# GroupNorm softmax attention, rotary linear attention and a low-band MLP on images

A Trainium2 kernel in raw Bass, and a series of changes to it. Each change is traced through the code, then its result is given.

The kernel takes eight images through group normalisation, softmax attention and a projection, then layer normalisation, a rotary linear attention with a three-tap depthwise term, and a GELU MLP on a half-resolution band. Each engine has its own instruction stream: a prologue, a `first` body, a `Fori` over the middle images, a `last` body and an epilogue. A body walks 64 slots in which image `i` passes through softmax attention, image `i - 1` through the post tiles, and part of image `i + 1` is prepared. TensorE fills two alternating `work` banks, ScalarE and VectorE empty them, GPSIMD scales the values, takes reciprocal roots and rotates q, and the sync engine moves data by DMA. Buffers are reused from image to image, and semaphore counts that grow by a fixed amount per image order the uses.

## The inputs

The reference program's inputs, by name, type and shape:

~~~text
x: float32 [8, 256, 32, 32]
L0_conv_gn_w: float32 [256]
L0_conv_gn_b: float32 [256]
L0_conv_w_qkv: float32 [768, 256]
L0_conv_b_qkv: float32 [768]
L0_conv_w_proj: float32 [256, 256]
L0_conv_b_proj: float32 [256]
L1_attn_Wqk: float32 [256, 512]
L1_attn_bqk: float32 [512]
L1_attn_lepe_w: float32 [256, 1, 3]
L1_attn_lepe_b: float32 [256]
L1_ffn_fc1_w: float32 [1024, 256]
L1_ffn_fc1_b: float32 [1024]
L1_ffn_fc2_w: float32 [128, 1024]
L1_ffn_fc2_b: float32 [128]
~~~

## The kernel

This version passes the check below. Parts that the changes do not touch are left out, as marked.

~~~python
from contextlib import ExitStack
import numpy as np
import concourse.bass as bass
from concourse import mybir
F32 = mybir.dt.float32
F32R = mybir.dt.float32r
ALU = mybir.AluOpType
ACT = mybir.ActivationFunctionType
AX_X = mybir.AxisListType.X
P = 128
B, C, L = 8, 256, 1024
NC = C // P
NG = 2
HG, D = 4, 32
NB = L // P
HALF = 512
HID = 1024
LL = C // 2
GN_SIZE = 8
UNITS = NG * NB * HG
PHASE = NB * HG
DMA = 16
CONSTS = {}
# ... lines 24 to 30 left out
CONST_W = _at
PARAMS = {}
# ... lines 33 to 37 left out
PARAM_W = _at
POST_AT = {
# ... lines 40 to 51 left out
ELU_AT = {17: 0, 18: 1, 19: 2, 20: 3, 27: 4, 28: 5, 29: 6, 30: 7}
# ... lines 53 to 56 left out
AHEAD = {"gn": 1, "pq0": 1, "pk0": 1, "pv0": 1, "pq1": 0, "pk1": 0, "pv1": 0}
def tiles_of(post, pre1, pre0):
    out = []
    for s in range(UNITS):
        for on, at in ((post, POST_AT), (pre1, PRE1_AT), (pre0, PRE0_AT)):
            if on:
                out += at.get(s, [])
    return out
STEADY = tiles_of(True, True, True)
BANK = {tile: n % 2 for n, tile in enumerate(STEADY)}
LISTS = {"prologue": [("w1", 0), ("w1", 1)] + [t for ts in PRE0_AT.values() for t in ts],
         "first": tiles_of(False, True, True), "steady": STEADY,
         "last": tiles_of(True, True, False), "epilogue": tiles_of(True, False, False)}
BEFORE = {"first": "prologue", "steady": "steady", "last": "steady", "epilogue": "last"}
BANK[("w1", 0)], BANK[("w1", 1)] = 0, 1
def tile_before(kind, tile):
    here = LISTS[kind]
    same = [t for t in here[:here.index(tile)] if BANK[t] == BANK[tile]]
    if same:
        return same[-1], 0
    if kind == "prologue":
        return None, 0
    return [t for t in LISTS[BEFORE[kind]] if BANK[t] == BANK[tile]][-1], 1
# ... lines 80 to 82 left out
def build(nc, x, wqkv_t, wproj_t, wqk, fc1_t, fc2_t, params, consts, out):
    with ExitStack() as ctx:
        def sb(name, shape, dt=F32):
            return ctx.enter_context(nc.sbuf_tensor(name, shape, dt))
        def sem(name):
            return ctx.enter_context(nc.semaphore(name))
# ... lines 89 to 145 left out
        ps_s = [ctx.enter_context(nc.psum_tensor(f"ps_s{n}", [P, L], F32)) for n in range(2)]
        ps_o = ctx.enter_context(nc.psum_tensor("ps_o", [P, L], F32))
        work = [ctx.enter_context(nc.psum_tensor(f"work{n}", [P, HALF], F32)) for n in range(2)]
        def bank(tile):
            return work[BANK[tile]]
        def const(name):
            return con[:, CONSTS[name][0]:CONSTS[name][1]]
        def param(name, n=None):
            a, b = PARAMS[name]
            return par[:, a:b] if n is None else par[:, a + n:a + n + 1]
# ... lines 156 to 213 left out
        LOADS = 7 * DMA
        READ = {
# ... lines 216 to 230 left out
        def image_of(i, tile):
            return i + AHEAD.get(tile[0], -1)
        block = ctx.enter_context(nc.Block())
        def bodies(eng, prologue, body, epilogue):
            prologue()
            body("first", 0, False, True)
            with eng.Fori(1, B - 1) as i:
                body("steady", i, True, True)
            body("last", B - 1, True, False)
            epilogue()
        @block.sync
        def _(sp):
            def load_image(b):
                if isinstance(b, int) and b == 0:
                    pass
                else:
                    sp.wait_ge(made["pv1"], 2 * b)
                sp.dma_start(xg[:, :, :], x_v[b]).then_inc(x_in, DMA)
            def load_residual(b):
                if not (isinstance(b, int) and b == 0):
                    sp.wait_ge(stored, NC * DMA * b)
                sp.dma_start(x1[:, :, :], x_v[b]).then_inc(xres_in, DMA)
            def stack_q(b, g):
                sp.wait_ge(lo_done, 8 * b + 4 * g + 2)
                for h in range(HG):
                    for row, part in enumerate((hi, hi, lo, lo)):
                        sp.dma_start(q_st[g][D * row:D * row + D, h, :].bitcast(F32),
                                     part[D * h:D * h + D, :].bitcast(F32)).then_inc(q_stacked, DMA)
            def stack_k(b, g, half, done_units=None):
                if half == 0:
                    sp.wait_ge(lo_done, 8 * b + 4 * g + 4)
                elif done_units is not None:
                    sp.wait_ge(scores_ready, done_units)
                cols = slice(half * HALF, half * HALF + HALF)
                signal = k_stacked_b if half else k_stacked_a
                for h in range(HG):
                    for row, part in enumerate((hi, lo, hi, lo)):
                        sp.dma_start(k_st[D * row:D * row + D, h, cols].bitcast(F32),
                                     part[D * h:D * h + D, cols].bitcast(F32)).then_inc(signal, DMA)
            def store(b, c):
                sp.wait_ge(out_done, 2 * b + c + 1)
                sp.dma_start(out_v[b][:, c], x1[:, c, :]).then_inc(stored, DMA)
            def prologue():
                load_image(0)
                for dst, src in ((con[:, :], consts), (par[:, :], params), (w_qkv[:, :, :], wqkv_t),
                                 (fc1_nat, fc1_t), (w_qk[:, :, :], wqk), (w_proj[:, :, :], wproj_t),
                                 (w2[:, :, :], fc2_t)):
                    sp.dma_start(dst, src).then_inc(weights_in, DMA)
                stack_q(0, 0)
                stack_k(0, 0, 0)
                stack_k(0, 0, 1)
# ... lines 282 to 296 left out
            def epilogue():
                for c in range(NC):
                    store(B - 1, c)
                sp.wait_ge(stored, NC * DMA * B)
            bodies(sp, prologue, body, epilogue)
        @block.tensor
        def _(pe):
            def claim(kind, i, tile):
                before, earlier = tile_before(kind, tile)
                if before is None:
                    return
                signal, per_image, after = READ[before[0]]
                pe.wait_ge(signal, per_image * image_of(i - earlier, before) + after(before[1]))
            def scores(i, s):
# ... lines 311 to 314 left out
                if s % PHASE == PHASE // 2:
                    pe.wait_ge(k_stacked_b, 16 * DMA * (2 * i + g + 1))
                if s >= 2 or not (isinstance(i, int) and i == 0):
                    pe.wait_ge(probs_ready, UNITS * i + s - 1)
                for half in range(2):
# ... lines 320 to 323 left out
            def weigh_values(i, g, j):
                n = 2 * NB * i + NB * g + j
                pe.wait_ge(v_scaled_ready, n + 1)
                if j == 0 and not (isinstance(i, int) and i == 0 and g == 0):
                    pe.wait_ge(att_done, 4 * i + 2 * g)
                for half in range(2):
                    cols = slice(half * HALF, half * HALF + HALF)
                    for h in range(HG):
                        mm = pe.matmul(ps_o[D * h:D * h + D, cols], v_scaled[:, j % 2, D * h:D * h + D],
                                       probs[:, j % 2, h, cols], start=(j == 0), stop=(j == NB - 1))
                mm.then_inc(pv_done, 1)
            def project_heads(kind, i, tile):
                name, half = tile
                g = int(name[2])
                col = (0 if name[1] == "q" else C) + P * g
                b = image_of(i, tile)
                pe.wait_ge(gn_done, NC * (b + 1))
                for c in range(NC):
                    mm = pe.matmul(bank(tile)[:, :], w_qkv[:, c, col:col + P],
                                   xg[:, c, half * HALF:half * HALF + HALF], start=(c == 0), stop=(c == NC - 1))
                mm.then_inc(made[name], 1)
            def project_values(kind, i, tile):
                name, part = tile
                col = 2 * C + P * int(name[2])
                pe.wait_ge(gn_done, NC * (image_of(i, tile) + 1))
                for n in range(4):
                    nb = 4 * part + n
                    for c in range(NC):
                        mm = pe.matmul(bank(tile)[:, P * n:P * n + P], xg[:, c, P * nb:P * nb + P],
                                       w_qkv[:, c, col:col + P], start=(c == 0), stop=(c == NC - 1))
                mm.then_inc(made[name], 1)
            def group_means(kind, i, tile):
                pe.wait_ge(gn_step, 10 * image_of(i, tile) + 4)
                pe.matmul(bank(tile)[:, 0:2 * NC], const("gn_mean"),
                          gn_mom[:, :, :].rearrange("p c t -> p (c t)"), start=True, stop=True)\
                  .then_inc(made["gn"], 1)
            def to_tokens(tile, src, wait):
                for n in range(2):
                    for c in range(NC):
                        nb = 2 * tile[1] + n
                        mm = pe.transpose(bank(tile)[:, C * n + P * c:C * n + P * c + P],
                                          src[:, c, P * nb:P * nb + P], const("ident"))
                mm.then_inc(made[tile[0]], 1)
            def to_channels(tile, src):
                c, half = tile[1] % 2, tile[1] // 2
                for n in range(4):
                    mm = pe.transpose(bank(tile)[:, P * n:P * n + P],
                                      src[:, 4 * half + n, P * c:P * c + P], const("ident"))
                mm.then_inc(made[tile[0]], 1)
            def post_tile(kind, i, tile):
                name, n = tile
                b = image_of(i, tile)
                ps = bank(tile)
                if name == "proj":
                    c, half = n % 2, n // 2
# ... lines 379 to 389 left out
                elif name in ("k", "q"):
                    g, half = (n % 2, n // 2) if name == "k" else (n // 2, n % 2)
                    pe.wait_ge(ln_ch_done, 4 * b + 2 * half + 2)
                    col = (C if name == "k" else 0) + P * g
                    for c in range(NC):
                        mm = pe.matmul(ps[:, :], w_qk[:, c, col:col + P],
# ... lines 396 to 398 left out
                elif name == "kT":
                    g, half = n // 2, n % 2
                    pe.wait_ge(elu_done, 8 * b + 2 * half + g + 1)
                    for t in range(4):
                        nb = 4 * half + t
                        mm = pe.transpose(ps[:, P * t:P * t + P], qk_ch[:, g, P * nb:P * nb + P], const("ident"))
                    mm.then_inc(made[name], 1)
                elif name == "kv":
                    pe.wait_ge(krot_done, 4 * b + 2 * n + 2)
                    for r, at in ((1, P), (0, 0)):
                        for nb in range(NB):
                            mm = pe.matmul(ps[:, at:at + P], rot_tok[:, r, nb, :], tok[:, nb, P * n:P * n + P],
                                           start=(nb == 0), stop=(r == 1 and nb == NB - 1))
                    mm.then_inc(kv_half, 1)
                elif name == "kv2":
                    pe.wait_ge(kvc_done, 2 * b + n + 1)
                    pe.matmul(ps[:, 0:P], const("rot"), kv_c[:, n, :], start=True, stop=True)\
                      .then_inc(made[name], 1)
                elif name == "den":
# ... lines 418 to 425 left out
                elif name == "out":
# ... lines 427 to 429 left out
                    for t in range(4):
                        nb = 4 * half + t
                        for r, kv in enumerate((kv_c, kv_s)):
                            mm = pe.matmul(ps[:, P * t:P * t + P], rot_ch[:, r, P * nb:P * nb + P], kv[:, g, :],
                                           start=(r == 0), stop=(r == 1))
                    mm.then_inc(made[name], 1)
                elif name == "uT":
                    pe.wait_ge(lepe_step, 6 * (b + 1))
                    to_tokens(tile, x1, None)
                elif name == "ll":
                    pe.wait_ge(csum_done, 4 * (b + 1))
                    for nb in range(NB):
                        mm = pe.matmul(ps[:, 64 * nb:64 * nb + 64], csum[:, nb, :], const("pair_rows"),
                                       start=True, stop=True)
                    mm.then_inc(made[name], 1)
# ... lines 445 to 456 left out
                elif name == "up":
                    pe.wait_ge(band_done, b + 1)
                    pe.matmul(ps[:, :], const("spread")[:, P * n:P * n + P], band[:, :], start=True, stop=True)\
                      .then_inc(made[name], 1)
            def kv_rotate(i, n):
                b = i - 1
                pe.wait_ge(kvb_done, 2 * b + n + 1)
                pe.matmul(bank(("kv", n))[:, 0:P], const("rot_t"), kv_b[:, n, :], start=False, stop=True)\
                  .then_inc(made["kv"], 1)
            def post_slot(kind, i, s):
                if s in (23, 27):
                    kv_rotate(i, (s - 23) // 4)
                for tile in POST_AT.get(s, []):
                    claim(kind, i, tile)
                    post_tile(kind, i, tile)
            def pre_tile(kind, i, tile):
                claim(kind, i, tile)
                {"g": group_means, "q": project_heads, "k": project_heads,
                 "v": project_values}[tile[0][0 if tile[0] == "gn" else 1]](kind, i, tile)
            def prologue():
                pe.wait_ge(weights_in, LOADS)
                for half in range(2):
                    for c in range(NC):
                        mm = pe.matmul(work[half][:, :], const("interp")[:, LL * c:LL * c + LL],
                                       fc1_nat[:, c, half * HALF:half * HALF + HALF],
                                       start=(c == 0), stop=(c == NC - 1))
# ... lines 483 to 488 left out
            def body(kind, i, post, ahead):
                for s in range(UNITS):
# ... lines 491 to 496 left out
                    for tile in PRE1_AT.get(s, []):
                        pre_tile(kind, i, tile)
                    for tile in PRE0_AT.get(s, []) if ahead else []:
                        pre_tile(kind, i, tile)
                    if s % HG == 2:
# ... lines 502 to 506 left out
            def epilogue():
                weigh_values(B - 1, NG - 1, NB - 1)
                for s in range(UNITS):
                    post_slot("epilogue", B, s)
            bodies(pe, prologue, body, epilogue)
        @block.scalar
        def _(act):
            def exponentials(i, s):
                j, h = s % PHASE // HG, s % HG
                if s >= 2 * HG or not (isinstance(i, int) and i == 0):
                    act.wait_ge(pv_done, 2 * NB * i + s // HG - 1)
                act.wait_ge(max_ready, UNITS * i + s + 1)
                act.activation(probs[:, j % 2, h, :], ps_s[s % 2][:, :], ACT.Exp, bias=negmax[:, s % 4:s % 4 + 1],
                               accum_out=sums[:, j % 2, h:h + 1]).then_inc(probs_ready, 1)
            def copy_attention(i, g):
                act.wait_ge(pv_done, 2 * NB * i + NB * (g + 1))
                if not (isinstance(i, int) and i == 0):
                    act.wait_ge(made["proj"], 4 * i)
                for half in range(2):
                    cols = slice(half * HALF, half * HALF + HALF)
                    act.copy(att[:, g, cols], ps_o[:, cols]).then_inc(att_done, 1)
            def gn_apply(b, c):
                act.wait_ge(gn_step, 10 * b + 10)
                act.activation(xg[:, c, :], xg[:, c, :], ACT.Identity, bias=gn_sh[:, c:c + 1],
                               scale=gn_a[:, c:c + 1]).then_inc(gn_done, 1)
            def lepe_bias(b, c):
                act.wait_ge(made["x1T"], 4 * (b + 1))
                act.activation(x1[:, c, :], x1[:, c, :], ACT.Identity, bias=param("lepe_b", c)).then_inc(u_bias, 1)
            def high_part(i, tile):
                name, half = tile
                g, b = int(name[2]), image_of(i, tile)
                is_k = name[1] == "k"
                done = 2 * b + g
                if not (isinstance(done, int) and done == 0) or is_k:
                    if is_k:
                        act.wait_ge(q_stacked, 16 * DMA * (done + 1))
                    else:
                        act.wait_ge(k_stacked_b, 16 * DMA * done)
                act.wait_ge(made[name], 2 * b + half + 1)
                act.activation(hi[:, half * HALF:half * HALF + HALF], bank(tile)[:, :], ACT.Identity,
                               bias=param("bk" if is_k else "bq", g)).then_inc(hi_done, 1)
            def post_tile(i, tile):
                name, n = tile
                b = image_of(i, tile)
                ps = bank(tile)
                if name == "lnT":
                    c, half = n % 2, n // 2
                    act.wait_ge(made[name], 4 * b + n + 1)
                    act.copy(ln_ch[:, c, 1 + half * HALF:1 + half * HALF + HALF], ps[:, :])\
                       .then_inc(ln_ch_done, 1)
                elif name in ("k", "q"):
                    g = n % 2 if name == "k" else n // 2
                    col = (NG if name == "k" else 0) + g
                    m = (0 if name == "k" else 4) + n
                    if m >= 2:
                        act.wait_ge(elu_done, 8 * b + m - 1)
                    act.wait_ge(made[name], 4 * b + n + 1)
                    act.activation(elu_x[:, n % 2, :], ps[:, :], ACT.Identity, bias=param("bqk", col))\
                       .then_inc(elu_x_done, 1)
                elif name == "ll":
                    act.wait_ge(made[name], b + 1)
                    act.copy(band[:, :], ps[:, :]).then_inc(ll_done, 1)
                elif name == "fc1":
                    act.wait_ge(made[name], 8 * b + n + 1)
                    act.activation(hid[:, n, :], ps[:, :], ACT.Gelu, bias=param("b1", n)).then_inc(gelu_done, 1)
                elif name == "rT":
                    c, half = n % 2, n // 2
                    act.wait_ge(made[name], 4 * b + n + 1)
                    act.copy(x1[:, c, half * HALF:half * HALF + HALF], ps[:, :]).then_inc(r_ch_done, 1)
            def elu_exp(b, m):
                act.wait_ge(elu_m_done, 8 * b + m + 1)
                act.activation(elu_e[:, m % 2, :], elu_e[:, m % 2, :], ACT.Exp).then_inc(exp_done, 1)
            def post_slot(i, s):
                if s in ELU_AT:
                    elu_exp(i - 1, ELU_AT[s])
                for tile in POST_AT.get(s, []):
                    post_tile(i, tile)
                if s in (20, 21):
                    lepe_bias(i - 1, s - 20)
                if s in (22, 26):
                    n = (s - 22) // 4
                    act.wait_ge(kv_half, 2 * (i - 1) + n + 1)
                    act.copy(kv_b[:, n, :], bank(("kv", n))[:, P:2 * P]).then_inc(kvb_done, 1)
            def pre_slot(i, at, s):
                for tile in at.get(s, []):
                    if tile[0][1] in "qk":
                        high_part(i, tile)
            def prologue():
                act.wait_ge(weights_ready, 1)
                for s in range(UNITS):
                    if s in (40, 41):
                        gn_apply(0, s - 40)
                    pre_slot(-1, PRE0_AT, s)
            def body(kind, i, post, ahead):
                for s in range(UNITS):
                    exponentials(i, s)
                    if s == 3 and kind != "first":
                        copy_attention(i - 1, 1)
                    if s == PHASE + 3:
                        copy_attention(i, 0)
# ... lines 607 to 613 left out
            def epilogue():
                copy_attention(B - 1, 1)
                for s in range(UNITS):
                    post_slot(B, s)
            bodies(act, prologue, body, epilogue)
        @block.vector
        def _(dve):
            def carry_wait():
                dve.memset(wait_carrier[:, :], 0.0)
            def maximum(i, s):
                dve.wait_ge(scores_ready, UNITS * i + s + 1)
                dve.tensor_reduce(negmax[:, s % 4:s % 4 + 1], ps_s[s % 2][:, :], AX_X, ALU.max, negate=True)\
                   .then_inc(max_ready, 1)
            def invert_sums(i, g, j):
                n = NB * g + j
                dve.wait_ge(probs_ready, UNITS * i + HG * (n + 1))
                dve.reciprocal(rsums[:, j % 2, :], sums[:, j % 2, :]).then_inc(rsums_ready, 1)
            def gn_statistics(b, c):
                dve.wait_ge(x_in, DMA * (b + 1))
                for half in range(2):
                    st = dve.bn_stats(gn_stats[:, c, half, :], xg[:, c, half * HALF:half * HALF + HALF])
                if c == NC - 1:
                    st.then_inc(gn_step, 1)
            def gn_moments(b):
                dve.wait_ge(gn_step, 10 * b + 1)
                carry_wait()
                for c in range(NC):
                    ag = dve.bn_aggr(gn_mom[:, c, :], gn_stats[:, c, :, :].rearrange("p a s -> p (a s)"))
                ag.then_inc(gn_step, 1)
                dve.wait_ge(gn_step, 10 * b + 2)
                dve.tensor_tensor(gn_sq[:, :], gn_mom[:, :, 0], gn_mom[:, :, 0], ALU.mult).then_inc(gn_step, 1)
                dve.wait_ge(gn_step, 10 * b + 3)
                dve.tensor_tensor(gn_mom[:, :, 1], gn_mom[:, :, 1], gn_sq[:, :], ALU.add).then_inc(gn_step, 1)
            def gn_variance(b):
                dve.wait_ge(made["gn"], b + 1)
                dve.tensor_copy(gn_grp[:, :, :].rearrange("p c t -> p (c t)"), bank(("gn", 0))[:, 0:2 * NC])\
                   .then_inc(gn_step, 1)
                dve.wait_ge(gn_step, 10 * b + 5)
                dve.tensor_tensor(gn_sq[:, :], gn_grp[:, :, 0], gn_grp[:, :, 0], ALU.mult).then_inc(gn_step, 1)
                dve.wait_ge(gn_step, 10 * b + 6)
                dve.scalar_tensor_tensor(out=gn_var[:, :], in0=gn_grp[:, :, 1], scalar=1e-5, in1=gn_sq[:, :],
                                         op0=ALU.add, op1=ALU.subtract).then_inc(gn_step, 1)
            def gn_affine(b):
                dve.wait_ge(gn_rsqrt, b + 1)
                dve.tensor_tensor(gn_a[:, :], gn_rs[:, :], param("gn_w"), ALU.mult).then_inc(gn_step, 1)
                dve.wait_ge(gn_step, 10 * b + 8)
                dve.tensor_tensor(gn_ma[:, :], gn_grp[:, :, 0], gn_a[:, :], ALU.mult).then_inc(gn_step, 1)
                dve.wait_ge(gn_step, 10 * b + 9)
                dve.tensor_tensor(gn_sh[:, :], param("gn_b"), gn_ma[:, :], ALU.subtract).then_inc(gn_step, 1)
            def low_part(i, tile):
                name, half = tile
                g, b = int(name[2]), image_of(i, tile)
                is_k = name[1] == "k"
                dve.wait_ge(hi_done, 8 * b + 4 * g + (2 if is_k else 0) + half + 1)
                cols = slice(half * HALF, half * HALF + HALF)
                dve.scalar_tensor_tensor(out=lo[:, cols], in0=bank(tile)[:, :],
                                         scalar=param("bk" if is_k else "bq", g),
                                         in1=hi[:, cols].bitcast(F32), op0=ALU.add, op1=ALU.subtract)\
                   .then_inc(lo_done, 1)
            def values(i, tile):
                name, part = tile
                g, b = int(name[2]), image_of(i, tile)
                if not (isinstance(b, int) and b == 0):
                    dve.wait_ge(v_scaled_ready, 2 * NB * (b - 1) + NB * (g + 1))
                dve.wait_ge(made[name], 2 * b + part + 1)
                bias = param("bv")[:, P * g:P * g + P].rearrange("p (o c) -> p o c", o=1)
                dve.tensor_tensor(v_tok[g][:, 4 * part:4 * part + 4, :],
                                  bank(tile)[:, :].rearrange("p (n c) -> p n c", n=4),
                                  bias.to_broadcast([P, 4, P]), ALU.add).then_inc(v_done, 1)
            def ln_statistics(b, n, src, step):
                for t in range(2):
                    st = dve.bn_stats(ln_st[:, t, :], src(t))
                st.then_inc(step, 1)
                dve.wait_ge(step, 12 * b + 3 * n + 1)
                carry_wait()
                for t in range(2):
                    ag = dve.bn_aggr(ln_mv[:, n, t, :], ln_st[:, t, :])
                ag.then_inc(step, 1)
                dve.wait_ge(step, 12 * b + 3 * n + 2)
                dve.tensor_scalar(ln_var[:, n, :], ln_mv[:, n, :, 1], 1e-5, None, ALU.add).then_inc(step, 1)
            def ln_normalise(b, n, src, rsqrt, done):
                dve.wait_ge(rsqrt, 4 * b + n + 1)
                for t in range(2):
                    nm = dve.tensor_scalar(tok[:, 2 * n + t, :], src(t), ln_mv[:, n, t, 0:1],
                                           ln_rs[:, n, t:t + 1], ALU.subtract, ALU.mult)
                nm.then_inc(done, 1)
            def x1_tokens(n):
                return lambda t: bank(("x1T", n))[:, C * t:C * t + C]
            def t2_tokens(n):
                return lambda t: t2[:, 2 * n + t, :]
            def four_heads(ap):
                return ap.rearrange("p (n h d) -> p n h d", n=4, h=HG)
            def post_tile(i, tile):
                name, n = tile
                b = image_of(i, tile)
                ps = bank(tile)
                if name == "proj":
                    c, half = n % 2, n // 2
# ... lines 712 to 719 left out
                elif name in ("k", "q"):
                    dve.wait_ge(elu_x_done, 8 * b + (4 if name == "q" else 0) + n + 1)
                    dve.tensor_scalar(elu_e[:, n % 2, :], elu_x[:, n % 2, :], 0.0, None, ALU.min)\
                       .then_inc(elu_m_done, 1)
                elif name == "kT":
# ... lines 725 to 728 left out
                    for r, table in enumerate(("cos_tok", "sin_tok")):
                        tab = const(table)[:, 4 * D * half:4 * D * half + 4 * D]\
                            .rearrange("p (n o d) -> p n o d", n=4, o=1).to_broadcast([P, 4, HG, D])
                        dst = rot_tok[:, r, 4 * half:4 * half + 4, :].rearrange("p n (h d) -> p n h d", h=HG)
                        mu = dve.tensor_tensor(dst, four_heads(ps[:, :]), tab, ALU.mult)
                    mu.then_inc(krot_done, 1)
                elif name == "kv2":
# ... lines 736 to 743 left out
                elif name == "out":
# ... lines 745 to 748 left out
                    dst = t2[:, 4 * half:4 * half + 4, P * g:P * g + P].rearrange("p n (h d) -> p n h d", h=HG)
                    dve.tensor_tensor(dst, four_heads(ps[:, :]), z.to_broadcast([P, 4, HG, D]), ALU.mult)\
                       .then_inc(attn_done, 1)
                elif name == "uT":
                    dve.wait_ge(attn_done, 4 * (b + 1))
                    dve.wait_ge(made[name], 4 * b + n + 1)
                    both = t2[:, 2 * n:2 * n + 2, :]
                    dve.tensor_tensor(both, ps[:, :].rearrange("p (n c) -> p n c", n=2), both, ALU.add)\
                       .then_inc(t2_done, 1)
                    dve.wait_ge(t2_done, 4 * b + n + 1)
                    ln_statistics(b, n, t2_tokens(n), ln2_step)
                elif name == "fc2":
                    dve.wait_ge(made[name], b + 1)
                    dve.scalar_tensor_tensor(out=band[:, :], in0=ps[:, :], scalar=param("b2"), in1=band[:, :],
                                             op0=ALU.add, op1=ALU.subtract).then_inc(band_done, 1)
                elif name == "up":
                    dve.wait_ge(r_ch_done, 4 * (b + 1))
                    dve.wait_ge(made[name], 2 * b + n + 1)
                    pairs = x1[:, n, :].rearrange("p (m t) -> p m t", t=2)
                    up = ps[:, :].rearrange("p (m o) -> p m o", o=1).to_broadcast([P, HALF, 2])
                    dve.tensor_tensor(pairs, up, pairs, ALU.add).then_inc(out_done, 1)
            def elu(b, m):
                is_q, n = m // 4, m % 4
                g, half = (n // 2, n % 2) if is_q else (n % 2, n // 2)
                if m == 4:
                    dve.wait_ge(made["kT"], 4 * (b + 1))
                dve.wait_ge(exp_done, 8 * b + m + 1)
                dve.scalar_tensor_tensor(out=qk_ch[:, g, half * HALF:half * HALF + HALF],
                                         in0=elu_x[:, m % 2, :], scalar=1.0, in1=elu_e[:, m % 2, :],
                                         op0=ALU.add, op1=ALU.max,
                                         accum_out=None if is_q else ksum[:, n:n + 1]).then_inc(elu_done, 1)
            def lepe(b, c, tap):
                if c == 0 and tap == 0:
                    dve.wait_ge(edges_zero, 2)
                    dve.wait_ge(ln_ch_done, 4 * (b + 1))
                dve.wait_ge(u_bias, 2 * b + c + 1)
                if tap > 0:
                    dve.wait_ge(lepe_step, 6 * b + 3 * c + tap)
                dve.scalar_tensor_tensor(out=x1[:, c, :], in0=ln_ch[:, c, tap:tap + L],
                                         scalar=param("lepe_w", 3 * c + tap), in1=x1[:, c, :],
                                         op0=ALU.mult, op1=ALU.add).then_inc(lepe_step, 1)
            LEPE_AT = {28: (0, 0), 30: (0, 1), 32: (0, 2), 35: (1, 0), 36: (1, 1), 37: (1, 2)}
            def post_slot(i, s):
                b = i - 1
                if s in (9, 10, 11, 12):
                    ln_normalise(b, s - 9, x1_tokens(s - 9), ln1_rsqrt, ln1_done)
                if s in (41, 42, 43, 44):
                    ln_normalise(b, s - 41, t2_tokens(s - 41), ln2_rsqrt, ln2_done)
                if s in ELU_AT:
                    elu(b, ELU_AT[s])
                if s in (23, 27):
                    n = (s - 23) // 4
                    dve.wait_ge(made["kv"], 2 * b + n + 1)
                    dve.tensor_tensor(kv_c[:, n, :], bank(("kv", n))[:, 0:P], const("head_mask"), ALU.mult)\
                       .then_inc(kvc_done, 1)
                for tile in POST_AT.get(s, []):
                    post_tile(i, tile)
                if s == 20:
                    dve.wait_ge(elu_done, 8 * b + 4)
                    dve.tensor_tensor(ksum_g[:, :], ksum[:, 0:NG], ksum[:, NG:2 * NG], ALU.add).then_inc(ksum_done, 1)
                    dve.wait_ge(ksum_done, b + 1)
                    for g in range(NG):
                        dve.tensor_scalar(kmean[:, g, :], const("head_mean"), ksum_g[:, g:g + 1], None, ALU.mult)\
                           .then_inc(kmean_done, 1)
                if s in LEPE_AT:
                    lepe(b, *LEPE_AT[s])
            def pre_slot(i, at, s):
                for tile in at.get(s, []):
                    if tile[0] == "gn":
                        gn_variance(image_of(i, tile))
                    elif tile[0][1] in "qk":
                        low_part(i, tile)
                    else:
                        values(i, tile)
            def prologue():
                dve.wait_ge(weights_in, LOADS)
                for c in range(NC):
                    dve.tensor_scalar(w_qkv[:, c, 0:C], w_qkv[:, c, 0:C], float(D) ** -0.5, None, ALU.mult)
                dve.tensor_scalar(param("bq"), param("bq"), float(D) ** -0.5, None, ALU.mult).then_inc(weights_ready, 1)
                for half in range(2):
                    dve.wait_ge(made["w1"], half + 1)
                    dve.tensor_copy(w1[:, half * HALF:half * HALF + HALF], work[half][:, :])\
                       .then_inc(weights_ready, 1)
                gn_statistics(0, 0)
                gn_statistics(0, 1)
                gn_moments(0)
                for s in range(UNITS):
                    pre_slot(-1, PRE0_AT, s)
                    if s == 39:
                        gn_affine(0)
            def body(kind, i, post, ahead):
                for s in range(UNITS):
                    maximum(i, s)
                    if s % HG == 0:
                        n = s // HG - 1
                        if n >= 0:
                            invert_sums(i, n // NB, n % NB)
                        elif kind != "first":
                            invert_sums(i - 1, NG - 1, NB - 1)
                    if post:
                        post_slot(i, s)
                    pre_slot(i, PRE1_AT, s)
                    if ahead:
                        if s in (33, 34):
                            gn_statistics(i + 1, s - 33)
                        if s == 35:
                            gn_moments(i + 1)
                        pre_slot(i, PRE0_AT, s)
                        if s == 39:
                            gn_affine(i + 1)
            def epilogue():
                invert_sums(B - 1, NG - 1, NB - 1)
                for s in range(UNITS):
                    post_slot(B, s)
            bodies(dve, prologue, body, epilogue)
        @block.gpsimd
        def _(pool):
            def scale_values(i, g, j):
                n = 2 * NB * i + NB * g + j
                pool.wait_ge(v_done, 4 * i + 2 * g + 2)
                if j >= 2 or not (isinstance(i, int) and i == 0 and g == 0):
                    pool.wait_ge(pv_done, n - 1)
                pool.wait_ge(rsums_ready, n + 1)
                r = rsums[:, j % 2, :].rearrange("p (h o) -> p h o", o=1)
                pool.tensor_tensor(v_scaled[:, j % 2, :].rearrange("p (h d) -> p h d", h=HG),
                                   v_tok[g][:, j, :].rearrange("p (h d) -> p h d", h=HG),
                                   r.to_broadcast([P, HG, D]), ALU.mult).then_inc(v_scaled_ready, 1)
            def gn_rsqrt_of(b):
                pool.wait_ge(gn_step, 10 * b + 7)
                pool.tensor_tensor(gn_rs[:, :], gn_var[:, :], const("minus_half")[:, 0:NC], ALU.pow)\
                    .then_inc(gn_rsqrt, 1)
            def rsqrt(step, b, n, done):
                pool.wait_ge(step, 12 * b + 3 * n + 3)
                pool.tensor_tensor(ln_rs[:, n, :], ln_var[:, n, :], const("minus_half")[:, 0:2], ALU.pow)\
                    .then_inc(done, 1)
            def rotate_q(b, n):
                g, half = n // 2, n % 2
                cols = slice(half * HALF, half * HALF + HALF)
                if n == 0:
                    pool.wait_ge(kv_half, 2 * (b + 1))
                if n == 2:
                    pool.wait_ge(made["out"], 4 * b + 2)
                pool.wait_ge(elu_done, 8 * b + 4 + n + 1)
                for r, table in enumerate(("cos_ch", "sin_ch")):
                    mu = pool.tensor_tensor(rot_ch[:, r, cols], qk_ch[:, g, cols], const(table)[:, cols], ALU.mult)
                mu.then_inc(qrot_done, 1)
            def after_norm(b, n):
                rows = slice(2 * n, 2 * n + 2)
                pool.wait_ge(ln2_done, 4 * b + n + 1)
                pool.tensor_tensor(t2[:, rows, :], t2[:, rows, :], tok[:, rows, :], ALU.add).then_inc(r_done, 1)
                pool.tensor_tensor(csum[:, rows, :], tok[:, rows, 0:C:2], tok[:, rows, 1:C:2], ALU.add)\
                    .then_inc(csum_done, 1)
            ROTATE_AT = {28: 0, 29: 1, 35: 2, 36: 3}
            def post_slot(i, s):
                b = i - 1
                if s in (8, 9, 10, 11):
                    rsqrt(ln1_step, b, s - 8, ln1_rsqrt)
                if s in ROTATE_AT:
                    rotate_q(b, ROTATE_AT[s])
                if s in (40, 41, 42, 43):
                    rsqrt(ln2_step, b, s - 40, ln2_rsqrt)
                if s in (41, 42, 43, 44):
                    after_norm(b, s - 41)
            def prologue():
                for col in (0, L + 1):
                    pool.memset(ln_ch[:, :, col:col + 1], 0.0).then_inc(edges_zero, 1)
                pool.wait_ge(weights_in, LOADS)
                gn_rsqrt_of(0)
# ... lines 917 to 929 left out
            def epilogue():
                scale_values(B - 1, NG - 1, NB - 1)
                for s in range(UNITS):
                    post_slot(B, s)
            bodies(pool, prologue, body, epilogue)
def constants():
# ... lines 936 to 944 left out
    con["rot_t"][:] = rot.T
    con["head_mask"][:] = (p[:, None] // D == p[None, :] // D) / L
    con["head_mean"][:] = (p[:, None] // D == np.arange(HG)[None, :]) / L
    con["pair_rows"][:] = 0.5 * (p[:, None] // 2 == np.arange(P // 2)[None, :])
# ... lines 949 to 960 left out
    for name, table in (("cos", np.cos(emb)), ("sin", np.sin(emb))):
        con[name + "_tok"][:] = table.reshape(NB, P, D).transpose(1, 0, 2).reshape(P, NB * D)
        con[name + "_ch"][:] = np.tile(table.T, (HG, 1))
    return np.ascontiguousarray(np.concatenate([con[n] for n in CONSTS], axis=1))
def kernel(x, L0_conv_gn_w, L0_conv_gn_b, L0_conv_w_qkv, L0_conv_b_qkv, L0_conv_w_proj, L0_conv_b_proj,
# ... lines 966 to 969 left out
    def halves(a):
        a = np.asarray(a)
        return np.ascontiguousarray(a.reshape(-1, P, a.shape[-1]).transpose(1, 0, 2))
    def columns(a):
        return np.asarray(a).reshape(-1, P).T
# ... lines 975 to 990 left out
    args = [nc.dram_tensor("in_" + n, a.shape, mybir.dt.from_np(a.dtype), kind="ExternalInput").ap()
            for n, a in arrays.items()]
    args.append(nc.dram_tensor("out_x", (B, C, 32, 32), F32, kind="ExternalOutput").ap())
# ... lines 994 to 997 left out
~~~

## The check

Each version is built for the chip and then run in the instruction-level simulator with its race detector on. The run must end, and the outputs must be finite and agree with the reference within bounds. A version can fail by a data race (a PSUM bank conflict among them), a semaphore race, a deadlock, NaN or inf, wrong values, a read of memory that it has not written, or a refusal by the build. The simulator fills memory that was never written with NaN and refuses most reads of bytes that still belong to an earlier tile.

## Change 1, to the kernel above

~~~diff
--- before.py
+++ after.py
@@ -558,7 +558,9 @@
                     g = n % 2 if name == "k" else n // 2
                     col = (NG if name == "k" else 0) + g
                     m = (0 if name == "k" else 4) + n
-                    if m >= 2:
+                    if m < 2:
+                        act.wait_ge(made["ll"], b)
+                    else:
                         act.wait_ge(elu_done, 8 * b + m - 1)
                     act.wait_ge(made[name], 4 * b + n + 1)
                     act.activation(elu_x[:, n % 2, :], ps[:, :], ACT.Identity, bias=param("bqk", col))\
~~~

In the k and q branch of ScalarE's `post_tile`, the change adds a wait for `made["ll"]` to reach `b` when `m < 2` and keeps the `elu_done` wait otherwise. Two things are to be checked: whether `made["ll"]` can reach `b` without any later ScalarE work, and whether `elu` has finished reading the previous image's `elu_x` before `post_tile` overwrites it.

`made["ll"]` grows by one per image: TensorE's ll branch increments it on the last of its eight matmuls, behind `pe.wait_ge(csum_done, 4 * (b + 1))`. `image_of` gives every post tile image `i - 1`, so one pass earlier ScalarE ran its own ll branch for image `b - 1`. There it stood at `act.wait_ge(made[name], b + 1)`, which for that image is the count `b`. The new wait asks for a count ScalarE has already seen, and for image 0 it asks for zero. No later ScalarE work is needed.

`elu` reads `elu_x[:, m % 2, :]` in the instruction that increments `elu_done`, eight times per image. GPSIMD's `rotate_q` with `n` = 3, at slot 36, waits for all eight. Behind it, at slots 41 to 44, `after_norm` brings `csum_done` to `4 * b` for image `b - 1`, which that image's ll matmuls await. So all eight reads are complete before `m` = 0 and 1 overwrite `elu_x`; larger `m` keep `elu_done` at `8 * b + m - 1`, the reader two places back.

Verdict: it passes the check.

Result: the version passed the check.

## Change 2, to the kernel above

~~~diff
--- before.py
+++ after.py
@@ -551,6 +551,8 @@
                 ps = bank(tile)
                 if name == "lnT":
                     c, half = n % 2, n // 2
+                    if not (isinstance(b, int) and b == 0):
+                        act.wait_ge(lepe_step, 6 * b)
                     act.wait_ge(made[name], 4 * b + n + 1)
                     act.copy(ln_ch[:, c, 1 + half * HALF:1 + half * HALF + HALF], ps[:, :])\
                        .then_inc(ln_ch_done, 1)
@@ -791,6 +793,8 @@
             def post_slot(i, s):
                 b = i - 1
                 if s in (9, 10, 11, 12):
+                    if s == 9 and not (isinstance(b, int) and b == 0):
+                        dve.wait_ge(csum_done, 4 * b)
                     ln_normalise(b, s - 9, x1_tokens(s - 9), ln1_rsqrt, ln1_done)
                 if s in (41, 42, 43, 44):
                     ln_normalise(b, s - 41, t2_tokens(s - 41), ln2_rsqrt, ln2_done)
~~~

The change adds a `lepe_step` wait before ScalarE's lnT copy into `ln_ch`, and a `csum_done` wait before VectorE's first `ln_normalise` into `tok`, both skipped for a literal zero `b`. Two things are to be checked: whether `csum_done` can reach `4 * b` without any later VectorE work, and whether `lepe_step` at `6 * b` covers every `lepe` read of the previous image's `ln_ch`.

`csum_done` gains one from each of GPSIMD's four `after_norm` calls, so `4 * b` covers images 0 to `b - 1`. For image `b - 1` those calls need `ln2_done` up to `4 * b`, which VectorE's `ln_normalise` supplies at slots 41 to 44 of the pass before. The `rsqrt` values behind them need `ln2_step` up to `12 * b`, from `ln_statistics` in that same pass. Both precede slot 9 of this pass in VectorE's stream, so the wait depends on nothing behind it.

`LEPE_AT` lists six calls, and each `lepe` reads `ln_ch[:, c, tap:tap + L]` in the instruction that increments `lepe_step`. Image `b` can add nothing before `dve.wait_ge(ln_ch_done, 4 * (b + 1))`, which needs ScalarE's four copies for image `b`. A count of `6 * b` is therefore exactly the finished reads of images 0 to `b - 1`. Those calls need `u_bias`, which ScalarE's `lepe_bias` issued at slots 20 and 21 one pass earlier, so the wait can be met. On the first loop trip both thresholds are zero.

Verdict: it passes the check.

Result: the version passed the check.

## Change 3, on top of change 2

~~~diff
--- before.py
+++ after.py
@@ -793,8 +793,6 @@
             def post_slot(i, s):
                 b = i - 1
                 if s in (9, 10, 11, 12):
-                    if s == 9 and not (isinstance(b, int) and b == 0):
-                        dve.wait_ge(csum_done, 4 * b)
                     ln_normalise(b, s - 9, x1_tokens(s - 9), ln1_rsqrt, ln1_done)
                 if s in (41, 42, 43, 44):
                     ln_normalise(b, s - 41, t2_tokens(s - 41), ln2_rsqrt, ln2_done)
@@ -814,6 +812,11 @@
                     for g in range(NG):
                         dve.tensor_scalar(kmean[:, g, :], const("head_mean"), ksum_g[:, g:g + 1], None, ALU.mult)\
                            .then_inc(kmean_done, 1)
+                if s in (23, 27):
+                    n = (s - 23) // 4
+                    dve.wait_ge(made["kv"], 2 * b + n + 1)
+                    dve.tensor_tensor(kv_c[:, n, :], bank(("kv", n))[:, 0:P], const("head_mask"), ALU.mult)\
+                       .then_inc(kvc_done, 1)
                 if s in LEPE_AT:
                     lepe(b, *LEPE_AT[s])
             def pre_slot(i, at, s):
~~~

The change removes VectorE's `csum_done` wait before `ln_normalise` and adds, after the tile loop in `post_slot`, a second copy of the block that writes `kv_c` and increments `kvc_done`. Two things are to be checked: whether each `kvc_done` count that TensorE awaits stands for the finished `kv_c` of that image and group, and whether `after_norm` finishes reading `tok` before `ln_normalise` overwrites it.

At slot 23, with `n` = 0, the block before the tile loop waits at `dve.wait_ge(made["kv"], 2 * b + n + 1)`, writes `kv_c[:, n, :]` and increments `kvc_done`. After the loop the added block writes the same `kv_c[:, n, :]`. Its wait is the same `made["kv"]` threshold, TensorE's count, met before the first write and silent about that write's end. The Trainium skill's page "VectorE: DVE Perf Modes" says the drain between VectorE ops is no data-visibility fence. The two writes of `kv_c` are unordered from image 0 on, a data race.

The count is wrong as well: `kvc_done` gains four per image, while TensorE waits for `2 * b + n + 1`, so group 0's two increments already satisfy group 1's wait for 2. Group 1 comes only at slot 27, so the pair at slot 23 is met first. Both blocks are written to store the same product; the doubled count could let TensorE read group 1's `kv_c` before it is written.

For `tok`, `after_norm` precedes the next image's `rsqrt` on GPSIMD, whose cores each work in order, so that place holds.

Verdict: it fails with a data race.

Result: the version failed with a data race.

~~~text
RaceCondition: Single-core race (core 0)
WRITE(kv_c) without proper synchronization with prior op WRITE(kv_c) which is DVE instruction #217, but this WRITE is only synchronized with DVE instructions through #214.
Prior Instruction I-4644 : DVE TensorTensor wait:S[made_kv]>=R[DVE_tmp_4641] out=[dt.float32@kv_c_set:[[256, 128], [1, 128]]] in=[dt.float32@work0_set:[[512, 128], [1, 128]], dt.float32@con_set+512:[[3784, 128], [1, 128]]] op=AluOpType.mult  update:S[kvc_done]++1
Current Instruction I-4646 : DVE TensorTensor wait:S[made_kv]>=R[DVE_tmp_4641] out=[dt.float32@kv_c_set:[[256, 128], [1, 128]]] in=[dt.float32@work0_set:[[512, 128], [1, 128]], dt.float32@con_set+512:[[3784, 128], [1, 128]]] op=AluOpType.mult  update:S[kvc_done]++1
~~~

## Change 4, on top of change 2

~~~diff
--- before.py
+++ after.py
@@ -793,8 +793,6 @@
             def post_slot(i, s):
                 b = i - 1
                 if s in (9, 10, 11, 12):
-                    if s == 9 and not (isinstance(b, int) and b == 0):
-                        dve.wait_ge(csum_done, 4 * b)
                     ln_normalise(b, s - 9, x1_tokens(s - 9), ln1_rsqrt, ln1_done)
                 if s in (41, 42, 43, 44):
                     ln_normalise(b, s - 41, t2_tokens(s - 41), ln2_rsqrt, ln2_done)
~~~

The change removes VectorE's `csum_done` wait before the first `ln_normalise` of an image and keeps ScalarE's `lepe_step` wait. Two things are to be checked: whether `ln1_rsqrt` can reach `4 * b + 1` only after `after_norm` has finished reading the previous image's `tok`, and whether the kv matmuls have finished reading that `tok` before `ln_normalise` overwrites it.

GPSIMD increments `ln1_rsqrt` in `rsqrt` at slots 8 to 11, four times per image, so `4 * b + 1` is the first call for image `b`. `after_norm` for image `b - 1` stands at slots 41 to 44 of the pass before. The Trainium skill's "GPSIMD Engine Reference" states that each Q7 core starts an instruction after finishing its share of the one before, and that completion needs all eight cores. Completion of that `rsqrt` therefore puts every core's `after_norm` reads of `tok` behind it. `dve.wait_ge(rsqrt, 4 * b + n + 1)` holds the overwrite until then.

The kv matmuls read `tok[:, nb, P * n:P * n + P]`, and their last one carries `mm.then_inc(kv_half, 1)`; the skill's TensorE page has matmuls complete in program order. ScalarE waits for `kv_half` before filling `kv_b`, and `kv_rotate` waits on `kvb_done` before raising `made["kv"]`. VectorE waits for that count at slots 23 and 27, up to `2 * b` for image `b - 1`. Both groups have finished reading before VectorE reaches slot 9 of the next pass.

Verdict: it passes the check.

Result: the version passed the check.

## Change 5, on top of change 2

~~~diff
--- before.py
+++ after.py
@@ -560,7 +560,9 @@
                     g = n % 2 if name == "k" else n // 2
                     col = (NG if name == "k" else 0) + g
                     m = (0 if name == "k" else 4) + n
-                    if m >= 2:
+                    if m < 2:
+                        act.wait_ge(made["ll"], b)
+                    else:
                         act.wait_ge(elu_done, 8 * b + m - 1)
                     act.wait_ge(made[name], 4 * b + n + 1)
                     act.activation(elu_x[:, n % 2, :], ps[:, :], ACT.Identity, bias=param("bqk", col))\
~~~

In the k and q branch of ScalarE's `post_tile`, the change adds a wait for `made["ll"]` to reach `b` when `m < 2`, beside the existing `elu_done` wait for larger `m`. Two things are to be checked: whether `made["ll"]` at `b` implies that `elu` has finished reading the previous image's `elu_x`, and whether TensorE can reach that count without any later ScalarE work.

`elu` reads `elu_x[:, m % 2, :]` in the instruction that increments `elu_done`, eight times per image, so image `b - 1` brings the count to `8 * b`. GPSIMD's `rotate_q` for that image's `n` = 3 waits for exactly this total at slot 36. Only behind it come the `after_norm` calls at slots 41 to 44, whose four increments take `csum_done` to `4 * b`. TensorE's ll matmuls for image `b - 1` wait for `4 * b` and then raise `made["ll"]` to `b`. The count thus stands for eight finished reads, and the writes with `m` = 0 and 1 follow them.

TensorE's ll tile for image `b - 1` belongs to the pass before, since `image_of` gives post tiles `i - 1`. In that pass ScalarE ran its own ll branch, waiting at `act.wait_ge(made[name], b + 1)` before `act.copy(band[:, :], ps[:, :])`; for image `b - 1` this is the count `b`. ScalarE has passed the threshold before it meets the new line, and for image 0 the threshold is zero, so no later ScalarE work is involved.

Verdict: it passes the check.

Result: the version passed the check.

## Change 6, on top of change 5

~~~diff
--- before.py
+++ after.py
@@ -551,8 +551,6 @@
                 ps = bank(tile)
                 if name == "lnT":
                     c, half = n % 2, n // 2
-                    if not (isinstance(b, int) and b == 0):
-                        act.wait_ge(lepe_step, 6 * b)
                     act.wait_ge(made[name], 4 * b + n + 1)
                     act.copy(ln_ch[:, c, 1 + half * HALF:1 + half * HALF + HALF], ps[:, :])\
                        .then_inc(ln_ch_done, 1)
~~~

The change removes ScalarE's `lepe_step` wait before the lnT copy into `ln_ch` and keeps the `made["ll"]` and `csum_done` waits. Two things are to be checked: whether `made["lnT"]` can reach `4 * b + n + 1` only after `lepe` has finished reading the previous image's `ln_ch`, and whether the k and q matmuls of that image have finished reading `ln_ch` before the copy.

Each `lepe` call reads `ln_ch[:, c, tap:tap + L]` and increments `lepe_step`, six times per image. TensorE's uT branch holds at `pe.wait_ge(lepe_step, 6 * (b + 1))`, which for image `b - 1` is `6 * b`, all six reads of that image. That wait stands in the pass before; the lnT transposes for image `b` come later in TensorE's stream. The Trainium skill's TensorE page has matmuls start and complete in program order, and a transpose is a matmul. `made["lnT"]` can reach `4 * b + n + 1` only behind those reads, and ScalarE's copy still waits for it.

The k and q matmuls wait on `ln_ch_done` and fill four tiles each per image. ScalarE empties those tiles with `act.activation(elu_x[:, n % 2, :], ps[:, :]`, behind `act.wait_ge(made[name], 4 * b + n + 1)`. For image `b - 1` and `n` = 3 this is `4 * b`, for k and for q. ScalarE passed both waits in the pass before, so these matmuls had completed, with their reads of `ln_ch`, before ScalarE reached the next image's copy.

Verdict: it passes the check.

Result: the version passed the check.
